# A change to a kernel

A Trainium2 kernel in raw Bass. Each change is traced through the code before it is run; then its result is given, and at the end why.

## The inputs

The reference program's inputs, by name, type and shape:

~~~text
x: float32 [3125, 256]
src: int32 [50000]
dst: int32 [50000]
edge_weight: float32 [50000]
L0_gnn_eps: float32 []
L0_gnn_W1: float32 [256, 512]
L0_gnn_b1: float32 [512]
L0_gnn_g1: float32 [512]
L0_gnn_beta1: float32 [512]
L0_gnn_W2: float32 [512, 1024]
L0_gnn_b2: float32 [1024]
L0_gnn_g2: float32 [1024]
L0_gnn_beta2: float32 [1024]
L0_gnn_W3: float32 [1024, 512]
L0_gnn_b3: float32 [512]
L0_gnn_g3: float32 [512]
L0_gnn_beta3: float32 [512]
L0_gnn_W4: float32 [512, 256]
L0_gnn_b4: float32 [256]
L0_ffn_router_w1: float32 [256, 128]
L0_ffn_router_b1: float32 [128]
L0_ffn_router_w2: float32 [128, 6]
L0_ffn_router_b2: float32 [6]
L0_ffn_expert_w1: float32 [6, 256, 256]
L0_ffn_expert_b1: float32 [6, 256]
L0_ffn_expert_w2: float32 [6, 256, 256]
L0_ffn_expert_b2: float32 [6, 256]
L0_ffn_expert_w3: float32 [6, 256, 256]
L0_ffn_expert_b3: float32 [6, 256]
L1_gnn_kernel: float32 [256, 256]
L1_gnn_bias: float32 [256]
L1_ffn_attention_mask: float32 [8, 1, 1, 128]
L1_ffn_wr: float32 [256, 1]
L1_ffn_br: float32 [1]
L1_ffn_w1: float32 [256, 1024]
L1_ffn_b1: float32 [1024]
L1_ffn_w2: float32 [1024, 256]
L1_ffn_b2: float32 [256]
L2_gnn_W1l: float32 [512, 256]
L2_gnn_b1: float32 [512]
L2_gnn_W1r: float32 [512, 256]
L2_gnn_W2l: float32 [256, 512]
L2_gnn_b2: float32 [256]
L2_gnn_W2r: float32 [256, 512]
L2_ffn_W_gat: float32 [256, 16]
L2_ffn_att_src: float32 [4, 4]
L2_ffn_att_dst: float32 [4, 4]
L2_ffn_b_gat: float32 [16]
L2_ffn_ln_gamma: float32 [16]
L2_ffn_ln_beta: float32 [16]
L2_ffn_W1: float32 [4, 256, 512]
L2_ffn_b1: float32 [4, 512]
L2_ffn_W2: float32 [4, 512, 256]
L2_ffn_b2: float32 [4, 256]
L2_ffn_edge_index: int32 [2, 32768]
L3_gnn_W: float32 [256, 256]
L3_gnn_b: float32 [256]
L3_ffn_gate_w: float32 [256, 16]
L3_ffn_gate_b: float32 [16]
L3_ffn_w1: float32 [16, 256, 512]
L3_ffn_b1: float32 [16, 512]
L3_ffn_w2: float32 [16, 512, 256]
L3_ffn_b2: float32 [16, 256]
L3_ffn_gamma: float32 [256]
L3_ffn_beta: float32 [256]
~~~

## The kernel

This version passes the check below. Parts that the changes do not touch are left out, as marked.

~~~python
from contextlib import ExitStack
import numpy as np
import concourse.bass as bass
import concourse.mybir as mybir
F32 = mybir.dt.float32
I32 = mybir.dt.int32
U32 = mybir.dt.uint32
U16 = mybir.dt.uint16
BF16 = mybir.dt.bfloat16
ALU = mybir.AluOpType
ACT = mybir.ActivationFunctionType
AX = mybir.AxisListType
N = 3125
P = 125
NT = N // P
D = 256
DK = D // 128
LANES = 128
# ... lines 19 to 34 left out
CHUNKS = [(c * CHUNK, min(CHUNK, N - c * CHUNK)) for c in range(FULL + 1)]
# ... lines 36 to 47 left out
SLOT = 5 * CHUNK
CELLS = N * NT
DUMP = P * CELLS
assert E_FULL == ET - 2 and 0 < E_TAIL < LANES
assert DUMP + ET * LANES <= LANES * CELLS < 2 ** 24
# ... lines 53 to 55 left out
Y_AT = 0
ACC_AT = Y_AT + NT * D
LATER_AT = ACC_AT + NT * D
WEIGHTS_AT = LATER_AT + 2304
YT_AT = WEIGHTS_AT + 4096
X_AT = YT_AT + DK * N
TMP_AT = X_AT + NT * D
ARENA = X_AT + 8 * N
REC_AT = ARENA - 2 * TG
EARLY_AT = REC_AT
ROW_AT = REC_AT - N
class Steps:
    def __init__(self, eng, sem):
        self.eng, self.sem, self.n, self.turn = eng, sem, 0, 0
# ... lines 70 to 112 left out
    def sem(self, name):
        self.sems.append(self.nc.alloc_semaphore(f"{self.name}_{name}"))
        return self.sems[-1]
# ... lines 116 to 119 left out
class Arena:
    def __init__(self, tensor, at, end=ARENA):
        self.t, self.at, self.end = tensor, at, end
    def take(self, *shape, rows=LANES, dtype=None):
        words = int(np.prod(shape))
        assert self.at + words <= self.end, (self.at, words, self.end)
        v = self.t[0:rows, self.at:self.at + words]
        self.at += words
        if dtype is not None:
            v = v.bitcast(dtype)
        if len(shape) == 2:
            v = v.rearrange("p (a b) -> p a b", a=shape[0])
        elif len(shape) == 3:
            v = v.rearrange("p (a b c) -> p a b c", a=shape[0], b=shape[1])
        return v
# ... lines 135 to 138 left out
def constants(nc, ctx, arena):
    def sb(name, shape):
        return ctx.enter_context(nc.sbuf_tensor(name, shape, F32))[:, :]
    a = Arena(arena, 0)
    c = {
        "ident": sb("ident", [LANES, LANES]),
        "ones": sb("ones", [LANES, LANES]),
        "before": sb("before", [LANES, LANES]),
        "after": sb("after", [LANES, LANES]),
        "zeros": arena[:, YT_AT:YT_AT + CLEARS],
        "lane": sb("lane", [LANES, LANES]),
        "reach": sb("nodes_reach", [P, NT]),
# ... lines 151 to 157 left out
    with Phase(nc, "const") as ph:
# ... lines 159 to 179 left out
        def _(dve):
            dve.wait_ge(s, 6)
            dve.tensor_copy(c["lane"], c["lane_i"])
            dve.tensor_copy(c["reach"], c["reach_i"]).then_inc(counted, 1)
# ... lines 184 to 186 left out
            dve.tensor_scalar_mul(c["reach"], c["reach"], float(SOURCES))
# ... lines 188 to 200 left out
        self.loaded, self.numbered, self.sent = sems("loaded"), sems("numbered"), sems("sent")
        self.step, self.totalled, self.summed = sems("step"), sems("totalled"), sems("summed")
        self.at = [0] * len(DIGITS)
# ... lines 204 to 217 left out
        for to, of in zip((self.rec[0].bitcast(I32), self.slot[0]), self.given):
# ... lines 219 to 261 left out
        for at in range(0, n, g):
# ... lines 263 to 298 left out
        self.at[k] = end
# ... lines 300 to 304 left out
class NumberingInSum:
    def __init__(self, order, k, first, prefix, each):
        self.order, self.k, self.first, self.at, self.each = order, k, first, prefix, each
# ... lines 308 to 315 left out
    def on_vector(self, dve, step):
# ... lines 317 to 329 left out
        if step == len(CELL_STEPS) - 1:
# ... lines 331 to 341 left out
        for _ in self.order.totals(dve, self.st, self.k):
# ... lines 343 to 345 left out
        for _ in range(self.pieces):
# ... lines 347 to 357 left out
class Reach:
    def __init__(self, nc, ctx, c, order, a, lanes_first, ends, w):
        self.c, self.order, self.lanes_first, self.ends, self.given = c, order, lanes_first, ends, w
        at = a.at
        self.compared = a.take(NT, LANES, rows=P)
        a.at = at
        self.found = a.take(NT, TG, rows=P)
        a.at = at
# ... lines 366 to 369 left out
        self.keep, self.apart = a.take(TG), a.take(TG)
# ... lines 371 to 382 left out
        self.loaded, self.copied, self.weights = (ph.sem(s) for s in ("edges_loaded", "firsts_copied", "attention_loaded"))
        self.lanes_loaded, self.asked = (ph.sem(s) for s in ("firsts_loaded", "lanes_found"))
        self.ready, self.step, self.guarded = ph.sem("ends_ready"), ph.sem("reach_step"), ph.sem("guard_set")
# ... lines 386 to 433 left out
    def lanes_of(self, dve, st):
        dve.wait_ge(self.lanes_loaded, 16)
        st.then(dve.tensor_tensor(self.compared, across(self.lanes, NT), over(self.c["reach"], LANES), ALU.is_lt))
# ... lines 437 to 440 left out
    def segments(self, dve, st):
# ... lines 442 to 445 left out
        st.done(tt(self.keep, key, self.key[:, 0:TG], ALU.is_equal))
# ... lines 447 to 450 left out
        st.then(dve.tensor_copy(self.carried, self.keep[:, 0:1]))
        st.then(dve.memset(self.keep[:, 0:1], 0.0))
        st.done(ts(self.apart, self.keep, -1.0, BIG, ALU.add, ALU.mult))
# ... lines 454 to 460 left out
    def ends_of(self, dve, st, part):
        dve.wait_ge(self.fetched, 16 * NT)
        for t in range(9 * part, min(9 * part + 9, NT)):
            st.done(dve.tensor_scalar(self.found[:, t, :], self.found[:, t, :], self.c["reach"][:, t:t + 1], None,
# ... lines 465 to 472 left out
class Edges:
    def __init__(self, keep, a, small):
        self.idx_w = keep.take(ET, dtype=I32)
        self.val_w = keep.take(ET)
# ... lines 477 to 483 left out
def clear_cells(act, table, sem, zeros, before=None):
    view = table.rearrange("(p f) o -> p (f o)", p=LANES)
    width = zeros.shape[1]
    for i, at in enumerate(range(0, CELLS, width)):
        n = min(width, CELLS - at)
# ... lines 489 to 491 left out
def edge_cells(nc, name, c, a, edges, src, dst, weight, clear, order):
# ... lines 493 to 496 left out
    with Phase(nc, name) as ph:
        step, loaded, blank, numbered = (ph.sem(s) for s in ("dve_step", "edges_loaded", "pads_blank", "dumps_numbered"))
# ... lines 499 to 516 left out
        def _(dve):
# ... lines 518 to 530 left out
            def cells(to, within, bucket):
# ... lines 532 to 535 left out
                st.then(stt(to, within, float(CELLS), key, ALU.mult, ALU.add))
# ... lines 537 to 550 left out
            cells(edges.idx_f, s_within, s_bucket)
            st.then(dve.tensor_copy(key, spare))
            cells(edges.idx_wf, d_within, d_bucket)
# ... lines 554 to 570 left out
        self.at, self.used, self.ready = 0, [0] * len(tables), None
# ... lines 572 to 576 left out
    def run(self, ph, pool, windows=None, between=None):
# ... lines 578 to 593 left out
        self.at = end
# ... lines 595 to 598 left out
def merge_equal(nc, name, c, a, edges, chain, windows, clear):
    eq = a.take(2, WIN * (WIN + 1) * LANES // 2).bitcast(BF16)
    eq_own = a.take(2, WIN * LANES // 2).bitcast(BF16).rearrange("p h (t f) -> p h t f", f=LANES)
    before = a.take(LANES // 2).bitcast(BF16)
# ... lines 603 to 606 left out
    with Phase(nc, name) as ph:
        turned, compared, own, summed, step, set_, taken = (
            ph.sem(s) for s in ("cells_turned", "compared", "own_ready", "equal_summed", "dve_step", "marks_set",
# ... lines 610 to 620 left out
        def _(pe):
# ... lines 622 to 632 left out
            for b, windows in enumerate(batches):
                if b >= 2:
                    pe.wait_ge(taken, b - 1)
                for w in windows:
                    pe.wait_ge(own, w + 1)
# ... lines 638 to 649 left out
        def _(dve):
# ... lines 651 to 654 left out
            dve.tensor_copy(before, c["before"]).then_inc(set_, 1)
            dve.wait_ge(set_, 3)
            def compare(w):
# ... lines 658 to 665 left out
                tt(eq_own[:, h, :, :], diagonal, across(before, WIN), ALU.mult).then_inc(own, 1)
# ... lines 667 to 686 left out
def degrees(nc, name, c, a, edges, degree, chain, clear, cleared, blank, guards):
# ... lines 688 to 690 left out
    with Phase(nc, name) as ph:
        step, ready, used, blanked = (ph.sem(x) for x in ("dve_step", "group_ready", "group_used", "tables_blanked"))
# ... lines 693 to 697 left out
        def _(act):
            each = (WINDOWS - first - 4) * CLEARS / CELLS
# ... lines 700 to 733 left out
                                         start=(first and h == 0 and j == 0), stop=(final and h == 1 and j == GROUP - 1))
                    last.then_inc(used, 1)
            turn(0, first=True)
            with pe.Fori(1, turns - 1) as i:
                turn(i)
            turn(turns - 1, final=True)
def cell_steps():
    for n, (_, cols) in enumerate(CHUNKS):
        each = SLOT // cols if cols == CHUNK else -(-NT // 2)
        for s in range(0, NT, each):
            yield n, s, min(each, NT - s), n * CHUNK * NT + s * cols, cols
CELL_STEPS = list(cell_steps())
# ... lines 746 to 755 stand in the diff
        cells = a.take(n_f, SLOT)
    else:
        cells = a.take(n_raw, SLOT)
    views = [t.rearrange("(p f) o -> p (f o)", p=LANES) for t in tables]
    eye = None if own is None else a.take(P, rows=P)
# ... lines 761 to 767 stand in the diff
            ps = ph.psum("sum", [LANES, 2, 4, 512])
        if aside is not None:
            aside.begin(ph, ps, features is not None)
# ... lines 771 to 776 stand in the diff
                sp.dma_start(bias[0], bias[1].unsqueeze(0).to_broadcast([P, D])).then_inc(loaded, 16)
            for k, (_, _, blocks, at, cols) in enumerate(CELL_STEPS):
                n = blocks * cols
                if k >= n_raw:
                    sp.wait_ge(converted if counts else used, k - n_raw + 1)
# ... lines 782 to 787 stand in the diff
                h = n % 2
                if counts:
                    pe.wait_ge(converted, k + 1)
                    now = cells[:, k % n_f, :]
                else:
                    pe.wait_ge(arrived[k % n_raw], 16 * (k // n_raw) + 16)
                    now = cells[:, k % n_raw, :]
                if first == 0 and n >= 2:
                    pe.wait_ge(copied, DK * (n - 1) if features is not None else tiles[n - 2][-1] + 1)
                if aside is not None:
                    aside.on_tensor(pe, k)
                for s in range(first, first + blocks):
                    at = (s - first) * cols
                    start, stop = s == 0, s == NT - 1
                    if features is not None:
# ... lines 803 to 810 left out
                if first == 0 and own is not None:
                    if n == 0:
                        pe.wait_ge(eye_ready, 1)
# ... lines 814 to 820 left out
        def _(act):
            if aside is not None:
                aside.on_scalar(act, nc)
            if features is None or scale is not None:
                return
            for n, (at, cols) in enumerate(CHUNKS):
                sums_done(act, n)
                for m in range(DK):
                    act.copy(features[:, m, at:at + cols], ps[:, n % 2, m, 0:cols]).then_inc(copied, 1)
        @block.vector
        def _(dve):
            st = Steps(dve, step)
            if own is not None:
                st.then(dve.tensor_scalar_add(own, own, 1.0))
                dve.tensor_scalar_mul(eye, c["ident"][0:P, 0:P], own[:, 0:1]).then_inc(eye_ready, 1)
            def sums(n):
                at, cols = CHUNKS[n]
                sums_done(dve, n)
                if scale is not None:
                    for m in range(DK):
                        dve.tensor_tensor(features[:, m, at:at + cols], ps[:, n % 2, m, 0:cols], scale[:, at:at + cols],
                                          ALU.mult).then_inc(copied, 1)
                elif into is not None:
                    for j, t in enumerate(tiles[n]):
                        of, x = ps[0:P, n % 2, j, 0:D], into[:, t, :]
                        if inverse is None:
                            dve.tensor_tensor(x, x, of, ALU.add).then_inc(copied, 1)
                        else:
                            dve.scalar_tensor_tensor(x, of, inverse[:, t:t + 1], x, ALU.mult, ALU.add).then_inc(copied, 1)
                    if stats is not None:
                        for t in tiles[n]:
                            dve.wait_ge(copied, t + 1)
                            st.done(dve.bn_stats(stats[:, t, :], into[:, t, :]))
            if bias is not None:
                dve.wait_ge(loaded, 16)
                st.then(dve.tensor_tensor(into, into, across(bias[0], NT), ALU.add))
            after = {CHUNK_END[n] + 2: n for n in range(len(CHUNKS))}
            for k, (n, _, blocks, _, cols) in enumerate(CELL_STEPS):
                if counts:
# ... lines 860 to 865 stand in the diff
                if k in after:
                    sums(after[k])
                if aside is not None:
                    aside.on_vector(dve, k)
            for n in range(len(CHUNKS)):
                if CHUNK_END[n] + 2 >= len(CELL_STEPS):
                    sums(n)
OUT_BANKS = 4
def quads():
    return [(t, min(4, NT - t)) for t in range(0, NT, 4)]
def flat(ap):
    return ap.rearrange("p a b -> p (a b)")
def to_features(nc, name, c, arena, y, yt, prepare, table=None, loads=(), roots=None, beside=None, later=(), arrived=(),
                combine=None, product=None, product_table=None):
    with Phase(nc, name) as ph:
        loaded = ph.sem("loaded")
        step = ph.sem("dve_step")
# ... lines 883 to 888 left out
        weights, multiplied, taken = (ph.sem(s) for s in ("weights_loaded", "multiplied", "products_taken"))
# ... lines 890 to 892 left out
        beside_work(ph, block, beside)
# ... lines 894 to 943 left out
        def _(pe):
            if yt is None:
# ... lines 946 to 956 left out
            def multiply(q, first, n):
                w = product[0]
                pe.wait_ge(copied, DK * q + DK)
                for t in range(first, first + n):
                    if t >= 4:
                        pe.wait_ge(taken, t - 3)
                    for k in range(DK):
                        last = pe.matmul(ps[0:P, 4 + t % 4, 0:w.shape[2]], yt[:, k, t * P:(t + 1) * P], w[:, k, :],
# ... lines 965 to 977 left out
        def _(act):
            def root(t, n):
                act.activation(roots[:, t:t + n], roots[:, t:t + n], ACT.Sqrt).then_inc(rooted, 1)
            def copy(q, t, n):
                for k in range(DK):
                    u = DK * q + k
                    act.wait_ge(transposed, u + 1)
                    act.copy(yt[:, k, t * P:(t + n) * P], ps[:, u % banks, 0:n * P]).then_inc(copied, 1)
# ... lines 986 to 988 left out
            for q, (t, n) in enumerate(quads()):
                if combine is not None:
                    act.wait_ge(asked, q + 1)
                    root(t, n)
                    if q and yt is not None:
                        copy(q - 1, *quads()[q - 1])
                elif yt is not None:
                    copy(q, t, n)
            if combine is not None and yt is not None:
# ... lines 998 to 1000 left out
def row_statistics(dve, st, x, stats, mean, root, spare, tiles=range(NT), before=None, known=False):
    for t in tiles:
        if before is not None:
            before(t)
        if not known:
            st.done(dve.bn_stats(stats[:, t, :], x[:, t, :]))
# ... lines 1007 to 1009 left out
    stats, mean, root, spare = stats[:, lo:hi, :], mean[:, lo:hi], root[:, lo:hi], spare[:, lo:hi]
    st.then(dve.tensor_tensor(mean, stats[:, :, 1], stats[:, :, 4], ALU.add))
    st.then(dve.tensor_scalar_mul(mean, mean, 0.5))
    st.then(dve.tensor_tensor(spare, stats[:, :, 1], mean, ALU.subtract))
    st.then(dve.tensor_tensor(spare, spare, spare, ALU.mult))
    st.then(dve.tensor_tensor(root, stats[:, :, 2], stats[:, :, 5], ALU.add))
    st.then(dve.scalar_tensor_tensor(root, root, 1.0 / (2 * half), spare, ALU.mult, ALU.add))
    return dve.tensor_scalar_add(root, root, EPS)
def layer_norm(nc, name, c, arena, x, y, yt, table=None, loads=(), beside=None, plus=None, later=(), arrived=(),
               combine=None, a=None, product=None, product_table=None, known=None):
    a = a or Arena(arena, TMP_AT)
    stats = a.take(NT, 6, rows=P) if known is None else known
    mean, root, spare = (a.take(NT, rows=P) for _ in range(3))
    def prepare(dve, st, quad_ready, asked, rooted, take=None):
        def add(t):
            xt, acc = x[:, t, :], plus[0][:, t, :]
            if plus[1] is None:
                st.then(dve.tensor_tensor(xt, xt, acc, ALU.add))
            else:
                st.then(dve.scalar_tensor_tensor(xt, acc, plus[1][:, t:t + 1], xt, ALU.mult, ALU.add))
# ... lines 1030 to 1034 left out
        if combine is None:
            row_statistics(dve, st, x, stats, mean, root, spare, before=plus and add, known=known is not None)\
# ... lines 1037 to 1051 left out
        for q, (first, n) in enumerate(quads()):
            row_statistics(dve, st, x, stats, mean, root, spare, range(first, first + n),
# ... lines 1054 to 1062 left out
    to_features(nc, name, c, arena, y, yt, prepare, table, loads, roots=root, beside=beside,
                later=later, arrived=arrived, combine=combine, product=product, product_table=product_table)
ELU_RING = 12
class NormElu:
    def __init__(self, a, ph, h, stats, gamma, beta):
        m = self.m = h.shape[1]
        self.h, self.stats, self.gamma, self.beta = h, stats, gamma, beta
        self.mv = a.take(m, 2)
        self.g, self.b, self.scale, self.shift = (a.take(m) for _ in range(4))
        self.e = a.take(ELU_RING, CHUNK)
        self.loaded, self.step, self.asked, self.rooted, self.scaled, self.exp_done, self.split, self.lowered, self.done = (
            ph.sem(s) for s in ("norm_loaded", "norm_step", "root_asked", "root_ready", "scale_ready", "exp_done",
                                "split_ready", "exp_lowered", "elu_done"))
# ... lines 1076 to 1079 left out
    def dve_scale(self, dve):
        st = Steps(dve, self.step)
        for f in range(self.m):
            st.done(dve.bn_aggr(self.mv[:, f, :], self.stats[:, f, :]))
        st.all()
        dve.tensor_scalar_add(self.scale, self.mv[:, :, 1], EPS).then_inc(self.asked, 1)
        dve.wait_ge(self.rooted, 1)
        st.then(dve.reciprocal(self.scale, self.scale))
        dve.wait_ge(self.loaded, 32)
        st.then(dve.tensor_tensor(self.scale, self.scale, self.g, ALU.mult))
        st.then(dve.tensor_tensor(self.shift, self.mv[:, :, 0], self.scale, ALU.mult))
        dve.tensor_tensor(self.shift, self.b, self.shift, ALU.subtract).then_inc(self.scaled, 1)
    def act_scale(self, act):
        act.wait_ge(self.asked, 1)
        act.activation(self.scale, self.scale, ACT.Sqrt).then_inc(self.rooted, 1)
        act.wait_ge(self.scaled, 1)
    def act_chunk(self, act, n):
        at, cols = CHUNKS[n]
        for f in range(self.m):
# ... lines 1099 to 1101 left out
            act.activation(self.e[:, u % ELU_RING, 0:cols], self.h[:, f, at:at + cols], ACT.Exp,
                           bias=self.shift[:, f:f + 1], scale=self.scale[:, f:f + 1]).then_inc(self.exp_done, 1)
        for f in range(self.m):
            act.wait_ge(self.exp_done, n * self.m + f + 1)
            act.activation(self.h[:, f, at:at + cols], self.h[:, f, at:at + cols], ACT.Relu,
                           bias=self.shift[:, f:f + 1], scale=self.scale[:, f:f + 1]).then_inc(self.split, 1)
    def dve_chunk(self, dve, n):
        at, cols = CHUNKS[n]
# ... lines 1110 to 1128 left out
def dense(nc, name, products, bias, out, func, stats=None, beside=None, norm=None):
    m = out.shape[1]
    with Phase(nc, name) as ph:
        loaded = ph.sem("weights_loaded")
# ... lines 1133 to 1137 left out
        beside_work(ph, block, beside)
# ... lines 1139 to 1173 left out
        def _(dve):
            if elu is not None:
                elu.dve_scale(dve)
            def measure(n):
                at, cols = CHUNKS[n]
                if stats is None:
                    return
                for fo in range(m):
                    dve.wait_ge(free, n * m + fo + 1)
                    dve.bn_stats(stats[:, fo, n * 6:n * 6 + 6], out[:, fo, at:at + cols])
            ahead(elu, lambda n: elu.dve_chunk(dve, n), measure)
def project(nc, name, ht, w, w_dram, out, bias=None, add=False, table=None, arrives={}, later=(), beside=None,
            norm=None):
    with Phase(nc, name) as ph:
        loaded = ph.sem("loaded")
        multiplied = ph.sem("multiplied")
        added = ph.sem("added")
        step = ph.sem("dve_step")
# ... lines 1192 to 1194 left out
        beside_work(ph, block, beside)
# ... lines 1196 to 1259 left out
def send_to_experts(nc, name, c, a, y, one, two, slots, expert_of, table, numbering=None):
# ... lines 1261 to 1271 left out
    before = a.take(LANES)
    with Phase(nc, name) as ph:
        step, counted, ready, set_ = (ph.sem(x) for x in ("dve_step", "counted", "slots_ready", "constants_set"))
# ... lines 1275 to 1338 left out
def run_experts(nc, name, c, a, table, expert_of, hidden, last, out_table, func, beside=None, numbering=None):
    e, _, f = hidden[0][0].shape
# ... lines 1341 to 1355 left out
    with Phase(nc, name) as ph:
# ... lines 1357 to 1371 left out
        beside_work(ph, block, beside)
# ... lines 1373 to 1537 left out
def last_norm(nc, name, a, combine, x, y, gamma, beta, out):
    stats = a.take(NT, 6, rows=P)
    mean, root, spare = (a.take(NT, rows=P) for _ in range(3))
    g, b = a.take(D, rows=P), a.take(D, rows=P)
    with Phase(nc, name) as ph:
        loaded, step, asked, rooted, ready, stored = (
            ph.sem(s) for s in ("loaded", "dve_step", "root_asked", "root_ready", "quad_ready", "stored"))
# ... lines 1545 to 1547 left out
        def _(dve):
# ... lines 1549 to 1561 left out
            for q, (first, n) in enumerate(quads()):
                row_statistics(dve, st, y, stats, mean, root, spare, range(first, first + n),
# ... lines 1564 to 1582 left out
def best_two(dve, st, c, scores, tmp, asked, answered):
    e = scores.shape[2]
    rank, one, two, rest, m1, m2, exp, total = tmp
# ... lines 1586 to 1604 left out
def router(nc, name, c, a, src_t, w_dram, b_dram, scores, softmax=False, picks=None, plus=None, beside=None):
# ... lines 1606 to 1610 left out
    with Phase(nc, name) as ph:
        loaded = ph.sem("loaded")
        multiplied = ph.sem("multiplied")
        step = ph.sem("dve_step")
# ... lines 1615 to 1621 left out
        beside_work(ph, block, beside)
# ... lines 1623 to 1660 left out
def gated_half(nc, name, c, a, weights, yt, x, y, z, w, chosen, func, beside=None, stats=None):
# ... lines 1662 to 1667 left out
    own, rank, gate = (a.take(NT, rows=P) for _ in range(3))
# ... lines 1669 to 1672 left out
    with Phase(nc, name) as ph:
        routed, loaded, loaded_last, b_loaded = (ph.sem(s) for s in ("router_loaded", "weights_loaded", "last_loaded",
                                                                     "last_bias_loaded"))
        scored, row_ready = ph.sem("rows_scored"), ph.sem("row_ready")
        multiplied, written, summed, kept = (ph.sem(s) for s in ("multiplied", "hidden_written", "outputs_summed",
                                                                 "outputs_kept"))
        step = ph.sem("dve_step")
# ... lines 1680 to 1682 left out
        beside_work(ph, block, beside)
# ... lines 1684 to 1700 left out
        def _(pe):
            pe.wait_ge(routed, 32)
            for n, (at, cols) in enumerate(CHUNKS):
                if n >= 4:
                    pe.wait_ge(row_ready, n - 3)
                for k in range(DK):
                    last = pe.matmul(ps_h[0:P, n % 4, 0:cols], wr[:, k:k + 1].to_broadcast([LANES, P]),
                                     yt[:, k, at:at + cols], start=(k == 0), stop=(k == DK - 1))
                last.then_inc(scored, 1)
            def outputs(n):
                at, cols = CHUNKS[n]
                pe.wait_ge(written, units * n + units)
                for t in range(4 * n, 4 * n + cols // P):
                    if t >= 4:
                        pe.wait_ge(kept, t - 3)
# ... lines 1716 to 1720 left out
            for n, (at, cols) in enumerate(CHUNKS):
                for m in range(units):
# ... lines 1723 to 1727 left out
                    for k in range(DK):
                        last = pe.matmul(ps_h[:, u % 4, 0:cols], w1[:, k, m * LANES:(m + 1) * LANES],
                                         yt[:, k, at:at + cols], start=(k == 0), stop=(k == DK - 1))
# ... lines 1731 to 1737 left out
        def _(act):
# ... lines 1739 to 1744 left out
            def keep(n):
                for t in range(4 * n, 4 * n + CHUNKS[n][1] // P):
                    act.wait_ge(summed, t + 1)
                    act.copy(z[:, t, :], ps_o[0:P, t % 4, 0:D]).then_inc(kept, 1)
            for n, (at, cols) in enumerate(CHUNKS):
# ... lines 1750 to 1755 left out
                if n:
                    keep(n - 1)
            keep(n)
        @block.vector
        def _(dve):
# ... lines 1761 to 1766 left out
            st.then(dve.tensor_reduce(own, spare.rearrange("p (t q) -> p t q", t=NT), AX.X, ALU.add))
            for t in range(NT):
                mine, lo, hi = own[:, t:t + 1], t * P, (t + 1) * P
# ... lines 1770 to 1774 left out
                st.then(dve.scalar_tensor_tensor(spare[:, lo:hi], row[:, lo:hi], mine, c["after"][0:P, 0:P],
                                                 ALU.is_equal, ALU.mult, accum_out=part[:, 2, t:t + 1]))
            st.then(dve.tensor_tensor(rank, part[:, 0, :], part[:, 1, :], ALU.add))
            st.then(dve.tensor_tensor(rank, rank, part[:, 2, :], ALU.add))
            st.then(dve.scalar_tensor_tensor(gate, rank, float(chosen), own, ALU.is_lt, ALU.mult))
            dve.wait_ge(b_loaded, 16)
            for t in range(NT):
                dve.wait_ge(kept, t + 1)
                st.then(dve.tensor_tensor(z[:, t, :], z[:, t, :], b2, ALU.add))
                st.then(dve.scalar_tensor_tensor(x[:, t, :], z[:, t, :], gate[:, t:t + 1], x[:, t, :], ALU.mult, ALU.add))
                st.done(dve.bn_stats(stats[:, t, :], x[:, t, :]))
# ... lines 1786 to 1788 left out
ROW = HEADS * GE + HEADS
# ... lines 1790 to 1792 left out
def attention_scores(nc, ctx, name, c, arena, reach, node, w, picks, src_table, starts_table, sums_table):
    a = Arena(arena, TMP_AT, REC_AT)
# ... lines 1795 to 1800 left out
    scale = a.take(2, LANES, rows=ROW)
    carry = a.take(2, ROW)
    share = a.take(2, ROW)
    edge, weight, a_dst = reach.edge, reach.weight, reach.a_dst
    head = lambda v: v.rearrange("p t (h g) -> p t h g", h=HEADS)
    by_head = lambda v: v.rearrange("p (h g) -> p h g", h=HEADS)
    def edge_sums():
        with Phase(nc, name + "_sums") as ph:
# ... lines 1809 to 1816 left out
            step = ph.sem("dve_step")
# ... lines 1818 to 1822 left out
            def _(sp):
                with nc.allow_non_contiguous_dma(reason="one word a node"):
                    sp.wait_ge(reach.ends_stored, 16)
                    sp.dma_start(reach.start, reach.ends[0:N, :].rearrange("(t p) o -> p (t o)", p=P))\
# ... lines 1827 to 1834 left out
            def _(pool):
# ... lines 1836 to 1838 left out
                gather(first_row, src_table, reach.first_key, started)
                for b, (at, n) in enumerate(BATCHES):
                    for t in range(at, at + n):
                        gather(edge[:, t, :], src_table, reach.source[:, t:t + 1], gathered[b])
                    if b == 0:
                        pool.wait_ge(starts_ready, 1)
                        for t in range(NT):
                            pool.indirect_dma_start(
                                starts_table, bass.IndirectOffsetOnAxis(ap=reach.start_i[:, t:t + 1].bitcast(U32), axis=0),
                                node[:, t, ROW:SRC_ROW], None).then_inc(spread, 16)
                pool.wait_ge(stored, 16 * len(BATCHES))
                gather(end_row, sums_table, reach.first_end, end_fetched)
                pool.wait_ge(merged, 1)
                pool.indirect_dma_start(sums_table, bass.IndirectOffsetOnAxis(ap=reach.first_end.bitcast(U32), axis=0),
                                        end_row, None).then_inc(sent, 16)
                pool.wait_ge(sent, 16)
                for t in range(NT):
                    gather(sums[:, t, :], sums_table, reach.end_i[:, t:t + 1], collected)
                pool.wait_ge(collected, 16 * NT)
            @block.scalar
            def _(act):
# ... lines 1860 to 1863 left out
                act.activation(scale, scale, ACT.Exp).then_inc(answered, 1)
# ... lines 1865 to 1867 left out
            def _(pe):
                pe.transpose(ps_w[0:ROW, 0:LANES], reach.whole.to_broadcast([LANES, ROW]), c["ident"]).then_inc(turned, 1)
# ... lines 1870 to 1878 left out
            def _(dve):
# ... lines 1880 to 1882 left out
                st.then(dve.tensor_scalar_add(reach.start, reach.start, 1.0))
                dve.tensor_copy(reach.start_i, reach.start).then_inc(starts_ready, 1)
# ... lines 1885 to 1893 left out
                for h in range(HEADS):
                    st.done(scan(a_dst[:, :, h], reach.keep, a_dst[:, :, h], 0.0, ALU.mult, ALU.add))
                st.all()
                for b, (at, n) in enumerate(BATCHES):
# ... lines 1898 to 1903 left out
                    for h in range(HEADS):
                        before = edge[:, at - 1, ROW + h:ROW + h + 1] if b else -BIG
                        st.done(scan(edge[:, r, ROW + h], reach.apart[:, r], weight[:, r, h], before, ALU.add, ALU.max))
# ... lines 1907 to 1914 left out
                    st.done(tt(back, back, over(reach.keep[:, r], HEADS), ALU.mult))
# ... lines 1916 to 1933 left out
                st.done(tt(scale[:, 0, :], then[:, 1, :], now[:, 1, :], ALU.subtract))
                st.then(tt(scale[:, 1, :], ps[0:ROW, LANES:2 * LANES], now[:, 1, :], ALU.subtract))
                st.then(ts(scale, scale, LOWEST, 0.0, ALU.max, ALU.min))
                dve.sem_inc(asked, 1)
                dve.wait_ge(answered, len(BATCHES) + 1)
                st.done(tt(scale[:, 0, :], scale[:, 0, :], whole, ALU.mult))
                st.then(tt(scale[:, 1, :], scale[:, 1, :], ps[0:ROW, 0:LANES], ALU.mult))
                st.then(scan(now[:, 0, :], scale[:, 0, :], scale[:, 1, :], 0.0, ALU.mult, ALU.add))
                dve.sem_inc(chained, 1)
                dve.wait_ge(returned, 1)
                st.done(ts(carry[:, 0, :], ps_b[:, 0:ROW], reach.carried[:, 0:1], 1.0, ALU.mult, ALU.mult))
                st.then(ts(carry[:, 1, :], ps_b[:, ROW:2 * ROW], reach.barred[:, 0:1], 1.0, ALU.add, ALU.mult))
# ... lines 1946 to 1959 left out
    def finish():
        k = HEADS * GE
        f = Arena(arena, a.at, REC_AT)
# ... lines 1963 to 1968 left out
        with Phase(nc, name + "_norm") as ph:
            loaded, step, asked, rooted, e_asked, e_done = (
                ph.sem(x) for x in ("loaded", "dve_step", "root_asked", "root_ready", "exp_asked", "exp_done"))
# ... lines 1972 to 2004 left out
                act.wait_ge(asked, 1)
                act.activation(root, root, ACT.Sqrt).then_inc(rooted, 1)
                act.wait_ge(e_asked, 1)
                act.activation(picks[6], picks[6], ACT.Exp).then_inc(e_done, 1)
    edge_sums()
    finish()
def residual_layers(nc, w, out):
    Phase.cleared = []
    dram = lambda name, shape, dt=F32: nc.dram_tensor(name, shape, dt, kind="Internal").ap()
    edge_tables = [dram(f"attention_edges_by_digit{k}", (EGP, 1)) for k in range(len(DIGITS))]
    lanes_first = dram("attention_lanes_first", (LANES, 1))
    ends = dram("attention_ends", (N + 1, 1))
# ... lines 2017 to 2022 stand in the diff
    pair_results = dram("results_by_expert", (PAIR_ROWS, D))
    with ExitStack() as ctx:
        arena = ctx.enter_context(nc.sbuf_tensor("arena", [LANES, ARENA], F32))[:, :]
        sb = lambda name, shape, dt=F32: ctx.enter_context(nc.sbuf_tensor(name, shape, dt))[:, :]
        c = constants(nc, ctx, arena)
        degree = sb("degree", [P, NT])
        def node(at, rows=P):
            return arena[0:rows, at:at + NT * D].rearrange("p (t d) -> p t d", d=D)
        x, y, acc = node(X_AT), node(Y_AT), node(ACC_AT)
        yt = arena[:, YT_AT:YT_AT + DK * N].rearrange("p (k n) -> p k n", k=DK)
        tmp = lambda: Arena(arena, TMP_AT, REC_AT)
        cleared = [ctx.enter_context(nc.semaphore(f"counts_cleared{k}")) for k in range(2)]
        cleared_w = ctx.enter_context(nc.semaphore("weights_cleared"))
        landed = [ctx.enter_context(nc.semaphore(f"counts_landed{k}")) for k in range(2)]
        landed_w = ctx.enter_context(nc.semaphore("weights_landed"))
        zeros = c["zeros"]
        zeros_u = zeros.bitcast(U16)
        clears = [(adjacent[k], cleared[k], zeros_u) for k in range(2)] + [(adjacent_w, cleared_w, zeros)]
        all_clear = [(sem, 16 * -(-CELLS // z.shape[1])) for _, sem, z in clears]
        early = Arena(arena, TMP_AT, EARLY_AT)
        later = Arena(arena, LATER_AT, WEIGHTS_AT)
        edges = Edges(later, Arena(arena, ACC_AT, LATER_AT), early)
        build_at = early.at
        e = w["L2_ffn_edge_index"]
        order = EdgeOrder(nc, ctx, c, [later, Arena(arena, REC_AT)], edge_tables, e[1, :], e[0, :])
        row_stats = sb("row_stats", [P, NT * 6]).rearrange("p (t s) -> p t s", t=NT)
        edge_cells(nc, "edges", c, early, edges, w["src"], w["dst"], w["edge_weight"], clears[0], order)
        chain = Chain(landed, adjacent, all_clear[0:2], edges.idx, edges.val, SOLO)
        chain_w = Chain([landed_w], [adjacent_w], all_clear[2:], edges.idx_w, edges.val_w)
        early.at = build_at
        merge_equal(nc, "equal", c, early, edges, chain, 34, clears[1])
        chain.ready = None
        x_view = w["x"].rearrange("(t p) d -> p t d", p=P)
        eps1 = sb("one_plus_eps", [P, 1])
        layer_norm(nc, "L0g_norm", c, arena, x, y, None,
                   loads=[(x, x_view), (eps1, w["L0_gnn_eps"].unsqueeze(0).to_broadcast([P, 1]))], beside=(chain, 5))
# ... lines 2059 to 2065 stand in the diff
        stats = [sb(f"batch_stats{i}", [LANES, 8 * 6 * len(CHUNKS)]).rearrange("p (m s) -> p m s", m=8) for i in range(2)]
        x_parts = [(t, end, ctx.enter_context(nc.semaphore(f"residual_loaded{t}")))
                   for t, end in ((0, 8), (8, 16), (16, NT))]
        h1, h2, h3 = wide(Y_AT, 4), wide(X_AT, 8), wide(Y_AT, 4)
        w1, w2, w3, w4 = (weight(WEIGHTS_AT, k, f) for k, f in ((2, 512), (4, 1024), (8, 512), (4, 256)))
        turns = {1: 5, 2: 20, 3: 21}
        row_bias = sb("row_bias", [P, D])
        before = None
        for i, (src, h, ws) in enumerate(((yt, h1, w1), (h1, h2, w2), (h2, h3, w3)), 1):
            m = h.shape[1]
            dense(nc, f"L0g_mlp{i}", [(src, ws, w[f"L0_gnn_W{i}"])], (small[:, 0:m], w[f"L0_gnn_b{i}"]), h,
                  ACT.Identity, stats[i % 2][:, 0:m, :], beside=(chain_w, turns[i]), norm=before)
            before = (Arena(arena, YT_AT, X_AT), h, stats[i % 2][:, 0:m, :], w[f"L0_gnn_g{i}"], w[f"L0_gnn_beta{i}"])
        project(nc, "L0g_out", h3, w4, w["L0_gnn_W4"], x, (row_bias, w["L0_gnn_b4"]), add=True,
                arrives={t: s for t, _, s in x_parts}, beside=(chain_w, 5), norm=before,
                later=[(s, x[:, t:end, :], x_view[:, t:end, :]) for t, end, s in x_parts])
        def sparse_experts(name, e, a, spare, one, two, w_one, w_two, target, hidden, last_layer, func,
                           beside=None, numbering=None):
# ... lines 2084 to 2087 left out
            run_experts(nc, name, c, a, pair_rows, expert_of, hidden, last_layer, pair_results, func, beside,
# ... lines 2089 to 2091 left out
        layer_norm(nc, "L0f_norm", c, arena, x, y, yt, beside=(chain_w, 2))
        a = tmp()
        picks = best_two_places(a, 6)
        _, one, two, _, _, _, w_two, w_one = picks
        at = a.at
# ... lines 2097 to 2099 left out
        dense(nc, "L0f_hidden", [(yt, wr, w["L0_ffn_router_w1"])], (small[:, 0:1], w["L0_ffn_router_b1"]), rh, ACT.Relu,
              beside=(chain_w, 2))
        spare = Arena(arena, WEIGHTS_AT, YT_AT)
        router(nc, "L0f_router", c, spare, rh, w["L0_ffn_router_w2"], w["L0_ffn_router_b2"], scores, softmax=True,
               picks=picks, beside=(chain_w, 2))
        a.at = at
        order.work(Arena(arena, ACC_AT, LATER_AT), Arena(arena, YT_AT, X_AT), 22)
        combine = sparse_experts(
            "L0f", 6, a, Arena(arena, WEIGHTS_AT, YT_AT), one, two, w_one, w_two, x,
            [(w["L0_ffn_expert_w1"], w["L0_ffn_expert_b1"]), (w["L0_ffn_expert_w2"], w["L0_ffn_expert_b2"])],
            (w["L0_ffn_expert_w3"], w["L0_ffn_expert_b3"]), ACT.Relu, (chain_w, None),
            NumberingInExperts(order, 0, 10, 3))
        wk = a.take(2, D)
        layer_norm(nc, "L1g_norm", c, arena, x, y, yt, combine=combine, a=a, product=(wk, w["L1_gnn_kernel"], None, acc))
        dense_sum(nc, "L1g_sum", c, tmp(), [adjacent_w], acc, into=x, bias=(row_bias, w["L1_gnn_bias"]),
                  beside=(order, 0, 212), stats=row_stats)
        layer_norm(nc, "L1f_norm", c, arena, x, y, yt, known=row_stats, beside=(order, 0, 8))
        gated_half(nc, "L1f", c, tmp(), Arena(arena, WEIGHTS_AT, YT_AT), yt, x, y, acc, w, max(1, int(0.5 * N)) - 1,
                   ACT.Gelu_apprx_tanh, beside=(order, 0, TG), stats=row_stats)
        layer_norm(nc, "L2g_norm", c, arena, x, y, yt, known=row_stats)
        inv = sb("inverse_degree", [P, NT])
        inv_row = arena[:, ROW_AT:ROW_AT + N]
# ... lines 2122 to 2128 stand in the diff
        a = Arena(arena, LATER_AT, YT_AT)
        w1l, w1r, w2l, w2r = a.take(2, 512), a.take(2, 512), a.take(4, D), a.take(4, D)
        dense(nc, "L2g_hidden", [(agg_t, w1l, w["L2_gnn_W1l"]), (yt, w1r, w["L2_gnn_W1r"])],
              (small[:, 0:4], w["L2_gnn_b1"]), ht, ACT.Relu, beside=(order, 1, 72))
        project(nc, "L2g_rows", ht, w2l, w["L2_gnn_W2l"], y, beside=(order, 1, 36))
        project(nc, "L2g_own", ht, w2r, w["L2_gnn_W2r"], x, (row_bias, w["L2_gnn_b2"]), add=True,
                beside=(order, 1, 36))
        gat = {n: w["L2_ffn_" + n] for n in ("W_gat", "att_src", "att_dst", "b_gat", "ln_gamma", "ln_beta")}
# ... lines 2137 to 2143 stand in the diff
        _, one, two, _, _, _, w_two, w_one = picks
        attention_scores(nc, ctx, "L2f_gat", c, arena, reach, node_rows, gat, picks, src_table, starts_table, sums_table)
        a = tmp()
        combine = sparse_experts("L2f", GE, a, Arena(arena, LATER_AT, YT_AT), one, two, w_one, w_two, x,
                                 [(w["L2_ffn_W1"], w["L2_ffn_b1"])], (w["L2_ffn_W2"], w["L2_ffn_b2"]), ACT.Gelu)
        wk = a.take(2, D)
# ... lines 2150 to 2156 stand in the diff
        _, one, two, _, _, _, w_two, w_one = picks
        at = a.at
        scores = a.take(NT, 16, rows=P)
        router(nc, "L3f_router", c, a, yt, w["L3_ffn_gate_w"], w["L3_ffn_gate_b"], scores, picks=picks)
        a.at = at
        combine = sparse_experts("L3f", 16, a, Arena(arena, LATER_AT, YT_AT), one, two, w_one, w_two, y,
                                 [(w["L3_ffn_w1"], w["L3_ffn_b1"])], (w["L3_ffn_w2"], w["L3_ffn_b2"]), ACT.Relu)
        last_norm(nc, "L3f_last", a, combine, x, y, w["L3_ffn_gamma"], w["L3_ffn_beta"], out)
def inverse(nc, name, degree, inv, first, c=None, inv_row=None):
    with Phase(nc, name) as ph:
        step, ready, turned = (ph.sem(s) for s in ("dve_step", "inverse_ready", "rows_turned"))
        ps = None if inv_row is None else ph.psum("row", [LANES, len(quads()), 512])
        block = ph.block()
        @block.vector
        def _(dve):
            st = Steps(dve, step)
            st.then(first(dve))
            dve.reciprocal(inv, inv).then_inc(ready, 1)
        if inv_row is None:
            return
        @block.tensor
        def _(pe):
            pe.wait_ge(ready, 1)
            for q, (t, n) in enumerate(quads()):
                for j in range(n):
                    last = pe.transpose(ps[:, q, j * P:(j + 1) * P], inv[:, t + j:t + j + 1].to_broadcast([P, LANES]),
# ... lines 2183 to 2185 left out
        def _(act):
            for q, (t, n) in enumerate(quads()):
                act.wait_ge(turned, q + 1)
                act.copy(inv_row[:, t * P:(t + n) * P], ps[:, q, 0:n * P])
# ... lines 2190 to 2209 left out
~~~

## The check

Each version is built for the chip and then run in the instruction-level simulator with its race detector on. The run must end, and the outputs must be finite and agree with the reference within bounds. A version can fail by a data race, a semaphore race, a deadlock, NaN or inf, wrong values, a read of memory that it has not written, or a refusal by the build. The simulator fills memory that was never written with NaN and refuses most reads of bytes that still belong to an earlier tile. The race detector takes semaphore waits and drains, with what follows from them, as order. Queue order serves between TensorE's matmuls and transposes, except in the row-tile case below; on another engine it does not order a compute instruction's write after an earlier compute instruction's read, whatever the distance. It also counts as data races, when nothing orders them, two engines on one PSUM bank and 32-partition quadrant, reads included; two matmuls from different row tiles of one tiling mode into one bank and quadrant; and two Pool instructions in which different Q7 cores both read or both write the same 16 partitions, the cores being counted from each operand's start partition. A wait on an engine's compute instruction covers its earlier compute instructions. Most reads of SBUF or PSUM bytes last written under another tensor's name are refused, padding included.

## Change 1, to the kernel above

~~~diff
--- before.py
+++ after.py
@@ -746,10 +746,11 @@
 FOLD_STEP, LANES_STEP, ENDS_STEP = 2, 20, 27
 CHUNK_END = [max(k for k, s in enumerate(CELL_STEPS) if s[0] == n) for n in range(len(CHUNKS))]
 def dense_sum(nc, name, c, a, tables, rows, features=None, scale=None, into=None, inverse=None, bias=None, own=None,
-              beside=None, aside=None, stats=None):
+              beside=None, aside=None, stats=None, keep=None):
     counts = len(tables) == 2
     n_raw = 3 if counts else 5
-    n_f = 2
+    n_f = 2 if keep is None else 3
+    kept_view = None if keep is None else keep.rearrange("(p f) o -> p (f o)", p=LANES)
     if counts:
         raw = a.take(n_raw, 2, SLOT // 2).rearrange("p r h w -> p (r h w)").bitcast(U16)
         raw = raw.rearrange("p (r h w) -> p r h w", r=n_raw, h=2)
@@ -761,7 +762,7 @@
     with Phase(nc, name) as ph:
         arrived = [ph.sem(f"cells_loaded{h}") for h in range(n_raw)]
         converted, used, copied = (ph.sem(s) for s in ("cells_converted", "cells_used", "sums_copied"))
-        step, loaded, eye_ready = (ph.sem(s) for s in ("dve_step", "weights_loaded", "eye_ready"))
+        step, loaded, eye_ready, kept = (ph.sem(s) for s in ("dve_step", "weights_loaded", "eye_ready", "cells_kept"))
         if features is not None:
             ps = ph.psum("sum", [LANES, 2, DK, 512])
         else:
@@ -771,6 +772,10 @@
         block = ph.block()
         beside_work(ph, block, beside)
         tiles = [range(at // P, (at + cols) // P) for at, cols in CHUNKS]
+        def keep_cells(sp, k):
+            _, _, blocks, at, cols = CELL_STEPS[k]
+            n = blocks * cols
+            sp.dma_start(kept_view[:, at:at + n], cells[:, k % n_f, 0:n]).then_inc(kept, 16)
         @block.sync
         def _(sp):
             if bias is not None:
@@ -782,6 +787,13 @@
                 for h, view in enumerate(views):
                     to = raw[:, k % n_raw, h, 0:n] if counts else cells[:, k % n_raw, 0:n]
                     sp.dma_start(to, view[:, at:at + n]).then_inc(arrived[k % n_raw], 16)
+                if keep is not None and k >= n_raw:
+                    keep_cells(sp, k - n_raw)
+            if keep is not None:
+                for k in range(len(CELL_STEPS) - n_raw, len(CELL_STEPS)):
+                    sp.wait_ge(converted, k + 1)
+                    keep_cells(sp, k)
+                sp.wait_ge(kept, 16 * len(CELL_STEPS))
         @block.tensor
         def _(pe):
             for k, (n, first, blocks, _, cols) in enumerate(CELL_STEPS):
@@ -860,6 +872,8 @@
                     dve.wait_ge(arrived[k % n_raw], 32 * (k // n_raw) + 32)
                     if k >= n_f:
                         dve.wait_ge(used, k - n_f + 1)
+                        if keep is not None:
+                            dve.wait_ge(kept, 16 * (k - n_f + 1))
                     w = blocks * cols
                     dve.tensor_tensor(cells[:, k % n_f, 0:w], raw[:, k % n_raw, 0, 0:w], raw[:, k % n_raw, 1, 0:w],
                                       ALU.add).then_inc(converted, 1)
@@ -2017,6 +2031,7 @@
     starts_table = dram("attention_starts", (EGP, HEADS))
     sums_table = dram("attention_sums", (EGP, SRC_ROW))
     adjacent = [dram(f"edge_counts{k}", (LANES * CELLS, 1), U16) for k in range(2)]
+    adjacent_f = dram("edge_counts", (LANES * CELLS, 1))
     adjacent_w = dram("edge_weights", (LANES * CELLS, 1))
     src_table = dram("gat_src_rows", (N, SRC_ROW))
     pair_rows = dram("rows_by_expert", (PAIR_ROWS, D))
@@ -2059,7 +2074,7 @@
         lanes = lambda v: v.rearrange("(p r) d -> p (r d)", p=LANES)
         degrees(nc, "degrees", c, Arena(arena, TMP_AT, EARLY_AT), edges, degree, chain, clears[2], all_clear[2],
                 [lanes(pair_rows), lanes(starts_table)], [ends])
-        dense_sum(nc, "L0g_sum", c, tmp(), adjacent, y, features=yt, own=eps1, beside=(chain_w, 26))
+        dense_sum(nc, "L0g_sum", c, tmp(), adjacent, y, features=yt, own=eps1, keep=adjacent_f, beside=(chain_w, 26))
         wide = lambda at, m: arena[:, at:at + m * N].rearrange("p (m n) -> p m n", m=m)
         weight = lambda at, k, f: arena[:, at:at + k * f].rearrange("p (k f) -> p k f", k=k)
         small = sb("column_bias", [LANES, 8])
@@ -2122,7 +2137,7 @@
         inverse(nc, "L2g_inverse", degree, inv, lambda dve: dve.tensor_scalar_max(inv, degree, 1.0), c, inv_row)
         agg_t = arena[:, ACC_AT:ACC_AT + DK * N].rearrange("p (k n) -> p k n", k=DK)
         order.work(Arena(arena, LATER_AT + 1536, YT_AT), Arena(arena, TMP_AT + 5 * SLOT, ROW_AT), 16)
-        dense_sum(nc, "L2g_sum1", c, Arena(arena, TMP_AT, ROW_AT), adjacent, y, features=agg_t, scale=inv_row,
+        dense_sum(nc, "L2g_sum1", c, Arena(arena, TMP_AT, ROW_AT), [adjacent_f], y, features=agg_t, scale=inv_row,
                   beside=(order, 1, 24), aside=NumberingInSum(order, 1, 0, 7, 3))
         a = tmp()
         ht = a.take(4, N)
@@ -2137,7 +2152,7 @@
         a = Arena(arena, ACC_AT, YT_AT)
         node_rows = a.take(NT, SRC_ROW, rows=P)
         reach = Reach(nc, ctx, c, order, a, lanes_first, ends, gat)
-        dense_sum(nc, "L2g_sum2", c, tmp(), adjacent, y, into=x, inverse=inv, beside=(reach,), aside=reach, stats=row_stats)
+        dense_sum(nc, "L2g_sum2", c, tmp(), [adjacent_f], y, into=x, inverse=inv, beside=(reach,), aside=reach, stats=row_stats)
         layer_norm(nc, "L2f_norm", c, arena, x, y, yt, known=row_stats, product=(reach.w, None, None, node_rows), product_table=src_table)
         picks_at = sb("gat_picks", [P, GE + 3 * NT * GE + 4 * NT])
         picks = best_two_places(Arena(picks_at, 0, picks_at.shape[1]), GE)
@@ -2150,7 +2165,7 @@
         layer_norm(nc, "L3g_norm", c, arena, x, y, yt, combine=combine, a=a,
                    product=(wk, w["L3_gnn_W"], (row_bias, w["L3_gnn_b"]), acc))
         inverse(nc, "L3g_inverse", degree, inv, lambda dve: dve.tensor_scalar_add(inv, degree, 1.0))
-        dense_sum(nc, "L3g_sum", c, tmp(), adjacent, acc, into=x, inverse=inv, stats=row_stats)
+        dense_sum(nc, "L3g_sum", c, tmp(), [adjacent_f], acc, into=x, inverse=inv, stats=row_stats)
         layer_norm(nc, "L3f_norm", c, arena, x, y, yt, known=row_stats)
         a = tmp()
         picks = best_two_places(a, 16)
~~~

### Trace

1. The hunks in order.
   - `dense_sum` gains `keep`. `n_f` is 3 when it is given, and `kept_view` is the DRAM table seen as 128 rows.
   - A semaphore `kept` is added.
   - `keep_cells(sp, k)` stores slot `k % n_f` of `cells` to `kept_view[:, at:at + n]` and adds 16 to `kept`.
   - The sync block calls it for step `k - n_raw` after load `k`. It then sends the last `n_raw` steps and waits for the total.
   - The vector block adds `dve.wait_ge(kept, 16 * (k - n_f + 1))`.
   - A DRAM tensor `adjacent_f`, float32, is added.
   - L0g_sum passes `keep=adjacent_f`.
   - L2g_sum1, L2g_sum2 and L3g_sum read `[adjacent_f]` in place of the two uint16 tables.

2. Sizes. `NT` is 25. `quads()` and `4 * n` in `gated_half` give four tiles a chunk, so CHUNK is 500, with six full chunks and a tail of 125. SLOT is 2500. `cell_steps` yields 5 steps for each full chunk (`each` = 5) and 2 for the tail (13 and 12 blocks): 32 steps. The columns run to 30 * 2500 + 1625 + 1500 = 78125 = CELLS. The kept stores therefore cover each of the 128 rows of `adjacent_f` fully, with no gap.

3. Does L0g_sum have room? Its ring of raw cells takes 3 * SLOT words and `cells` now 3 * SLOT, in all 15000, plus 125 for `eye`. `tmp()` runs from TMP_AT = X_AT + 6400 to REC_AT = X_AT + 25000 - 2 * TG, which is 18600 - 2 * TG words. The definition of TG is left out, so no exact total can be formed. The growth is one slot of 2500 words, and it fits if TG is at most 1737. No printed line shows that limit exceeded.

4. Do the later sums fit? With one table `counts` is False, `n_raw` is 5, and `cells` takes 5 * SLOT. The old form took 3 + 2 slots, the same 12500 words. In L2g_sum1 `order.work` takes its second arena from `TMP_AT + 5 * SLOT`, exactly behind those slots. No overlap arises.

5. Are the later sums' waits right? Load `k` goes to slot `k % 5`, after `used >= k - 4`. TensorE waits `arrived[k % 5] >= 16 * (k // 5) + 16`. For k = 0 that is 16 on semaphore 0; for k = 7, 32 on semaphore 2; for k = 31, 112 on semaphore 1. Load `k` cannot be issued before the matmuls of step `k - 5` have finished with the slot, and those waited for the earlier load. Only one load is in flight per semaphore, so each value has one meaning. The operands are fp32 SBUF, as the old converted cells were.

6. Who writes `adjacent_f` before it is read? The L0g_sum sync block ends in `sp.wait_ge(kept, 16 * len(CELL_STEPS))`, which is 512. All 32 stores add 512 in all, so this total can only be met by all of them. The readers are in later phases, and the name is the same tensor. The values are the fp32 sums that TensorE used in L0g_sum, so the counts are unchanged. This closes.

7. Is each store's source ready? At trip k = 3 SP waits `converted >= 1`, issues load 3, and stores slot 0 of step 0. At k = 17 it waits `converted >= 15` and stores step 14 from slot 2. At k = 31 it waits 29 and stores step 28. The tail waits `converted >= 30, 31, 32` for steps 29, 30 and 31. The store always follows its conversion, by DVE's own completion increment.

8. Can the ring stall? DVE at step k needs `used >= k - 2` and `kept >= 16 * (k - 2)`, thus stores 0 to k - 3. Store k - 3 is issued at SP trip k, which needs only `converted >= k - 2`, so step k - 3. Step 3 needs store 0 from trip 3, which needs step 0 alone. Step 31 needs store 28 from trip 31. TensorE needs `converted >= k + 1` and does not wait on `kept`. There is no cycle.

9. Does `kept >= 16 * (k - 2)` prove that store k - 3 has finished reading slot `k % 3`? At step 3 DVE waits `kept >= 16`, then overwrites slot 0, which store 0 reads. SP issues store 0 at trip 3 after `converted >= 1`. At trip 4 it waits `converted >= 2`, loads step 4, and issues store 1 on the same semaphore. At trip 5, after `converted >= 3`, store 2 follows. DVE has already given `converted` = 3 when it stands at step 3, because steps 0, 1 and 2 carry no `kept` wait. So stores 0, 1 and 2 may all be in flight while DVE waits for 16.

10. Does any line hold store 1 back until store 0 has landed? SP waits only on `converted` in the loop; its sole wait on `kept` is the final 512. Load arrivals do not order it either: load 3 precedes store 0 in issue. Store 1's sixteen increments, or a mixture of store 0's and store 1's, can raise `kept` to 16 with store 0 unfinished.

11. Does one issuing queue close this? No. On the Trainium skill's DMA page a transfer runs over up to 16 engines that finish independently, completion is not FIFO per issuing engine, and two transfers in flight sharing a semaphore can pass an intermediate threshold early; it asks for one semaphore per in-flight slot. The kernel's own loads are split that way in `arrived[k % n_raw]`, while `kept` is a single one with running thresholds.

12. Is it a passing corner only? At step 17 the threshold is 240, needing stores 0 to 14. Stores 15 and 16 need `converted >= 16` and `>= 17`, both already true when DVE reaches step 17. The same ambiguity is present at each of steps 3 to 31. It also leaves the DVE write of slot `k % 3` unordered after the store's read, a data race of the same origin.

13. Remaining places. The matmuls and the store only read `cells` together, which is harmless. The `used` bound with `n_f` = 3 still protects TensorE: step 3 waits `used >= 1`. PSUM banks and the `aside` calls are unchanged by the table swap in the printed lines.

14. Weighing. Space, coverage, later reads and progress hold as far as printed lines show. The fault is the intermediate wait on `kept`, which increments of different in-flight stores can meet, from step 3 of L0g_sum on. The wait is ambiguous as the code stands. The forecast is a semaphore race, with a data race on the slot as second choice.

Verdict before the run: it fails with a semaphore race (chance of passing: 8 in 100).

### Result

The version failed with a semaphore race.

~~~text
SemaphoreRace: DVE (I-6326) waits for semaphore $161 L0g_sum_cells_kept >= 16, which can be met by SP (I-5729) (incremented it to 16) and also by SP (I-5737) (incremented it to 48): on hardware the wait may pass after either.
~~~

## Trying a fix

Steps 9 and 10 found this: DVE's `L0g_sum_cells_kept >= 16` is step 3's wait for store 0, and SP's increments to 16 and to 48 come from stores that `converted` lets fly together. A repair needs one `kept` semaphore per slot of `cells`, counted per slot.

~~~diff
--- before.py
+++ after.py
@@ -763,5 +763,6 @@
         arrived = [ph.sem(f"cells_loaded{h}") for h in range(n_raw)]
         converted, used, copied = (ph.sem(s) for s in ("cells_converted", "cells_used", "sums_copied"))
-        step, loaded, eye_ready, kept = (ph.sem(s) for s in ("dve_step", "weights_loaded", "eye_ready", "cells_kept"))
+        step, loaded, eye_ready = (ph.sem(s) for s in ("dve_step", "weights_loaded", "eye_ready"))
+        kept = [] if keep is None else [ph.sem(f"cells_kept{h}") for h in range(n_f)]
         if features is not None:
             ps = ph.psum("sum", [LANES, 2, DK, 512])
@@ -776,5 +777,5 @@
             _, _, blocks, at, cols = CELL_STEPS[k]
             n = blocks * cols
-            sp.dma_start(kept_view[:, at:at + n], cells[:, k % n_f, 0:n]).then_inc(kept, 16)
+            sp.dma_start(kept_view[:, at:at + n], cells[:, k % n_f, 0:n]).then_inc(kept[k % n_f], 16)
         @block.sync
         def _(sp):
@@ -794,5 +795,6 @@
                     sp.wait_ge(converted, k + 1)
                     keep_cells(sp, k)
-                sp.wait_ge(kept, 16 * len(CELL_STEPS))
+                for h in range(n_f):
+                    sp.wait_ge(kept[h], 16 * len(range(h, len(CELL_STEPS), n_f)))
         @block.tensor
         def _(pe):
@@ -874,5 +876,5 @@
                         dve.wait_ge(used, k - n_f + 1)
                         if keep is not None:
-                            dve.wait_ge(kept, 16 * (k - n_f + 1))
+                            dve.wait_ge(kept[k % n_f], 16 * (k // n_f))
                     w = blocks * cols
                     dve.tensor_tensor(cells[:, k % n_f, 0:w], raw[:, k % n_raw, 0, 0:w], raw[:, k % n_raw, 1, 0:w],
~~~

Store k is issued only after `converted >= k + 1`, hence after DVE's wait for store k - 3, so each slot's semaphore has one store in flight. The final totals are 176, 176 and 160, together all 32 stores. Two more semaphores in L0g_sum are a small risk. The larger one is the later sums: their `aside` work now meets a vector block without conversions, and its left-out lines may have leaned on those waits. Chance of passing: 77 in 100.

The patched version passed the check.

The pass confirms that a semaphore per slot ends the ambiguous wait, and that the table swap and the final totals hold in the simulator; the patched version was not run on a chip. The patch cures the fault and gives up nothing of the change: three slots, all 32 stores and three sums on `adjacent_f` remain. The forecast's worry about `aside` was a guess at left-out lines, and the pass does not bear it out. No other printed place needs the repair. A semaphore per slot is one repair and not the only one: SP could also wait for each store's full count on a single `kept` before it issues the next store.

## Why change 1 failed

The deciding rule is the Trainium skill's, on its DMA page: stores in flight together complete in no fixed order, so an intermediate total on a semaphore that they share does not say which one landed.

Before the change no DMA read `cells` in L0g_sum. The `used` wait guarded the ring, and TensorE finishes its matmuls in program order.

A chip would be harmed too: DVE could overwrite a slot that a store is still reading and put wrong counts into `adjacent_f`. That overwrite was not run.

The trace in hindsight. Steps 9 and 10 decided it, and both hold. Recounted: 32 steps, 78125 columns, 15125 words taken in L0g_sum, threshold 240 at step 17.

Step 3 rested on the left-out TG; the failing version reached the simulator, so the build took it. Steps 5 and 13 rested on the left-out increments of `used`, and step 6 on the left-out end of a phase. The pass of the patched version settles space, coverage and progress for the check, since it keeps the three slots and the table swap.

The slot overwrite named in step 12 has the same origin; the patched version does not have it, because each slot's wait now names its own store.

To carry over. When a change adds DMA stores out of a ring of slots, check whether several stores can be in flight on one semaphore while a wait uses an intermediate total; a wait meant for one slot needs that slot's own semaphore, or an order that holds each store it does not count until the wait has passed or the stores it counts have landed.
